# A change to a kernel

A Trainium2 kernel in raw Bass. Each change is traced through the code before it is run; then its result is given, and at the end why.

## The inputs

From the reference program:

~~~python
kernel_name = 'mk_adj_resnorm_d2_adj_r2_a6f018'
~~~

The reference program's inputs, by name, type and shape:

~~~text
x: float32 [16, 512, 128]
adj: float32 [512, 512]
L0_gnn_alpha_train: float32 [512]
L0_gnn_w: float32 [128, 128]
L0_gnn_d: float32 [128]
L0_gnn_fc_in_w: float32 [128, 128]
L0_gnn_fc_in_b: float32 [128]
L1_gnn_W1: float32 [256, 128]
L1_gnn_b1: float32 [256]
L1_gnn_g1: float32 [256]
L1_gnn_be1: float32 [256]
L1_gnn_W2: float32 [128, 256]
L1_gnn_b2: float32 [128]
L1_gnn_g2: float32 [128]
L1_gnn_be2: float32 [128]
~~~

## The kernel

This version passes the check below. Parts that the changes do not touch are left out, as marked.

~~~python
from contextlib import ExitStack
from math import comb
import concourse.bass as bass
from concourse import mybir
F32 = mybir.dt.float32
F16 = mybir.dt.float16
BF16 = mybir.dt.bfloat16
ALU = mybir.AluOpType
ACT = mybir.ActivationFunctionType
AX_X = mybir.AxisListType.X
EULER_STEPS = 8
DT = 1.0 / EULER_STEPS
EPS = 1e-5
X_SCALE = 2.0 ** 6
L_SCALE = 2.0 ** 10
C_SCALE = 2.0 ** 8
W_SCALE = 2.0 ** 8
def resnorm_kernel(nc, x, adj, alpha, w, d, fc_w, fc_b, W1, b1, g1, be1, W2, b2, g2, be2, out):
    B, N, D = x.shape
    H = W1.shape[0]
    P = 128
    T = N // P
    HT = H // P
    GB = 4
    G = B // GB
    K3 = 3
    COEFS = EULER_STEPS + 1
    CW = D + 1
    NB = 8
    assert D == P and GB * P == N == 512 and K3 * K3 == COEFS and T == 4
    U_WT = 0
    U_AT = U_WT + 1
    U_R = U_AT + T
# ... lines 34 to 36 left out
    at = U_W2 + 1
    U_M2, U_M3 = [], []
    U_POW = []
# ... lines 40 to 45 left out
    U_F = at
    at = U_F + K3
# ... lines 48 to 50 left out
    U_U = at
    U_G = U_U + 1
    U_C = U_G + 1
    U_M3.append(U_C + K3)
    U_DINV = U_M3[-1] + 1
    U_BIAS = U_DINV + 1
    SETUP = U_BIAS + T
    V_Y1 = 0
    V_Y2 = V_Y1 + GB
    V_S = V_Y2 + GB
    V_T1 = V_S + T * GB
    V_H = V_T1 + T
    V_AGG = V_H + T
    V_Z = V_AGG + GB
    PER = V_Z + GB * HT
    HALF = NB // 2
    assert PER % NB == HALF and SETUP % NB == HALF
    CONSTS = 6
    U_OUT = SETUP + G * PER
    U_FIN = U_OUT + B
    PAIRS = B // 2
    PLACES = NB // 2
    assert (SETUP + PER) % NB == 0
    assert PAIRS == 2 * PLACES
    PARTS = 3
    Z_SCALE = W_SCALE * X_SCALE
    ctx = ExitStack()
    with ctx:
        def sb(name, shape, dt=F32):
            return ctx.enter_context(nc.sbuf_tensor(name, shape, dt))
        def sem(name):
            return ctx.enter_context(nc.semaphore(name))
        banks = ctx.enter_context(nc.psum_tensor("banks", [P, NB, 512], F32))
        def bank(u, cols=512):
            return banks[:, u % NB, 0:cols]
        z_all = sb("z_all", [P, HT, B * N])
        x1_all = sb("x1_all", [P, G, 2, T, GB * D], F16)
# ... lines 88 to 93 left out
        s2_x1 = sb("s2_x1", [P, 2, T, GB, D], F16)
        coef = sb("coef", [P, K3, 2, K3 * D], F16)
        bias = sb("bias", [P, T, K3 * D])
        w1t = sb("w1t", [P, 2, H], F16)
        w2t = sb("w2t", [P, HT, D])
        ident = sb("ident", [P, P])
        ident16 = sb("ident16", [P, P], F16)
        ones = sb("ones", [P, P])
        sums16 = sb("sums16", [P, T, 2 * K3], F16)
        adiag = sb("adiag", [P, P])
        shift_col = sb("shift_col", [P, PARTS - 1])
        shift_parts = sb("shift_parts", [P, PARTS + 1], BF16)
        shift_rows = sb("shift_rows", [P, N], BF16)
        ones_bf = sb("ones_bf", [P, P], BF16)
        ident_bf = sb("ident_bf", [P, P], BF16)
        half = sb("half", [P, 2 * T])
        scratch = sb("scratch", [P, 16])
        stats = sb("stats", [P, T, 2 * T, 6])
        mv = sb("mv", [P, T, 2 * T, 2])
        var = sb("var", [P, T, 2 * T])
        neg_mean = sb("neg_mean", [P, T, 2 * T])
        rstd = sb("rstd", [P, T, 2 * T])
        shift = sb("shift", [P, T, 2 * T])
        stats1 = sb("stats1", [P, HT, B, 6])
# ... lines 118 to 130 left out
        def setup_view(cols):
            a = cursor[0]
            cursor[0] += cols
            assert cursor[0] <= HT * B * N
            return zf[:, a:a + cols]
# ... lines 136 to 145 left out
        w_t = setup_view(D)
        wd_t = setup_view(D)
        w1_sb = setup_view(HT * D).rearrange("p (h d) -> p h d", h=HT)
        w2_sb = setup_view(H)
        dinv_row = setup_view(N)
        g_rows = setup_view(K3 * D)
        u_rows = setup_view(N)
        bias_cols = setup_view(COEFS * 2)
        d_col = setup_view(2)
        y_full = s01[:, :, :, :].rearrange("p k t c -> p (k t c)").rearrange("p (q h n) -> p q h n", q=2, h=HT)
        y_fin = feats[:, 0:2].rearrange("p i b h n -> p (i b h n)").bitcast(F32).rearrange(
            "p (q j b c) -> p q j b c", q=PLACES, j=2, b=GB)
        adj_loaded = sem("adj_loaded")
        w_loaded = sem("w_loaded")
        alpha_loaded = sem("alpha_loaded")
        bn_loaded = sem("bn_loaded")
        small_loaded = sem("small_loaded")
        x_loaded = sem("x_loaded")
        consts_ready = sem("consts_ready")
        ident16_ready = sem("ident16_ready")
        matmuls_done = sem("matmuls_done")
        bank_read = sem("bank_read")
# ... lines 168 to 191 left out
        ln_rstd = sem("ln_rstd")
        ln_shift = sem("ln_shift")
        x1_ready = sem("x1_ready")
        x1_hi = sem("x1_hi")
        x1_lo = sem("x1_lo")
        bn_var = sem("bn_var")
        bn_rstd = sem("bn_rstd")
        affine_ready = sem("affine_ready")
        y_full_ready = sem("y_full_ready")
        o_saved = sem("o_saved")
        fin_stats = sem("fin_stats")
        fin_mv = sem("fin_mv")
        fin_var = sem("fin_var")
        fin_rstd = sem("fin_rstd")
        fin_shift = sem("fin_shift")
        fin_act = sem("fin_act")
        last_pair_ready = sem("last_pair_ready")
        x1_saved = sem("x1_saved")
        gain_ready = sem("gain_ready")
        parts_ready = sem("parts_ready")
        parts_in_rows = sem("parts_in_rows")
        rows_ready = sem("rows_ready")
        stored = [sem(f"stored{q}") for q in range(PLACES)]
        x_tiled = x.rearrange("b (t p) d -> b p t d", p=P)
        out_tiled = out.rearrange("(g b) (t p) d -> g t p b d", b=GB, p=P)
        ctx.enter_context(nc.allow_non_contiguous_dma("columns of parameters"))
        block = ctx.enter_context(nc.Block())
        @block.sync
        def _(sp):
# ... lines 221 to 232 left out
            def transpose_x():
                sp.dma_start(x_feats.rearrange("p h t b n -> p (h t b) n"),
                             x_nodes[:, :, :, :, :].rearrange("p h t b d -> p (h t b d)"),
                             transpose=True).then_inc(x_transposed, 16)
            def save_x1(g):
                sp.wait_ge(x1_lo, g * T + T)
                sp.dma_start(x1_all[:, g].rearrange("p h t c -> p (h t c)"),
                             s2_x1[:, :, :, :, :].rearrange("p h t b d -> p (h t b d)")).then_inc(x1_saved, 16)
# ... lines 241 to 255 left out
            for q in range(PLACES):
                sp.wait_ge(stored[q], 32 * (PAIRS // PLACES))
        ROWS = 2 * GB
        FIN_STEPS = [(q, (0, ROWS)) for q in range(PLACES - 1)] + [(PLACES - 1, (0, GB)), (PLACES - 1, (GB, ROWS))]
        @block.gpsimd
        def _(pool):
            pool.memset(ident[:], 0.0).then_inc(consts_ready, 1)
            pool.memset(ones[:], 1.0).then_inc(consts_ready, 1)
            pool.memset(half[:], -0.5).then_inc(consts_ready, 1)
            pool.wait_ge(consts_ready, 1)
            pool.affine_select(out=ident[:], in_=ident[:], compare_op=ALU.not_equal, fill=1.0, base=0,
                               pattern=[[-1, P]], channel_multiplier=1).then_inc(consts_ready, 1)
            pool.memset(sums16[:], 0.0).then_inc(consts_ready, 1)
            pool.wait_ge(consts_ready, 5)
            pool.memset(sums16[:, :, 2:3], 1.0).then_inc(consts_ready, 1)
            pool.memset(ones_bf[:], 1.0)
            for t in range(T):
                pool.wait_ge(l_hi, t + 1)
                pool.tensor_tensor(l_split[:, 1, t, :], l_sb[:, t, :], l_split[:, 0, t, :],
                                   ALU.subtract).then_inc(l_lo, 1)
            pool.wait_ge(deg_ready, 1)
            pool.tensor_tensor(small[:, 6, :], small[:, 5, :], half[:, 0:T], ALU.pow).then_inc(dinv_ready, 1)
            def layernorm_columns(q, n, rows, var_ready, rstd_ready, shift_ready):
                a, e = rows
                pool.wait_ge(var_ready, n + 1)
                pool.tensor_tensor(rstd[:, q, a:e], var[:, q, a:e], half[:, a:e],
                                   ALU.pow).then_inc(rstd_ready, 1)
                pool.wait_ge(rstd_ready, n + 1)
                pool.tensor_tensor(shift[:, q, a:e], neg_mean[:, q, a:e], rstd[:, q, a:e],
                                   ALU.mult).then_inc(shift_ready, 1)
            def x1_low(t, n):
                pool.wait_ge(x1_hi, n + 1)
                pool.tensor_tensor(s2_x1[:, 1, t].rearrange("p b d -> p (b d)"), s01[:, 0, t],
                                   s2_x1[:, 0, t].rearrange("p b d -> p (b d)"), ALU.subtract).then_inc(x1_lo, 1)
            with pool.Fori(0, G) as g:
                for t in range(T):
# ... lines 292 to 294 left out
                x1_low(T - 1, g * T + T - 1)
            pool.wait_ge(bn_var, 1)
            pool.tensor_tensor(bnw[:, 1, :], bnw[:, 0, :], half[:, 0:HT], ALU.pow).then_inc(bn_rstd, 1)
            pool.wait_ge(bn_var, 2)
            pool.tensor_tensor(bnw[:, 1, 0:1], bnw[:, 0, 0:1], half[:, 0:1], ALU.pow).then_inc(bn_rstd, 1)
            with pool.Fori(0, PAIRS // PLACES) as k:
                for n, (q, rows) in enumerate(FIN_STEPS):
# ... lines 302 to 305 left out
        ACT_SETUP = len(act_reads)
# ... lines 307 to 309 left out
        ACT_PER = len(act_nth_v)
        row_sum, col_sum, degree, dinv, diag_sum = (small[:, n, :] for n in (4, 7, 5, 6, 1))
        X_HALVES = (slice(0, T // 2), slice(T // 2, T))
        def carry_act(n):
            nc.scalar.activation(scratch[:, n:n + 1], half[:, 0:1], ACT.Copy)
        def carry_dve(n):
            nc.vector.memset(scratch[:, n:n + 1], 0.0)
        @block.scalar
        def _(act):
# ... lines 319 to 324 left out
            def x_high():
                for ts in X_HALVES:
                    act.activation(x_nodes[:, 0, ts], x_raw[:, ts], ACT.Copy, scale=X_SCALE).then_inc(x_hi, 1)
            def take(u, dst, scale=1.0, cols=512):
                act.wait_ge(matmuls_done, u + 1)
                act.activation(dst, bank(u, cols), ACT.Copy, scale=scale).then_inc(act_read, 1)
# ... lines 331 to 351 left out
            def group(g, last):
                u0 = g * PER + SETUP
                def hi_of(v, dst, scale):
                    act.wait_ge(matmuls_done, u0 + (v + 1))
                    act.activation(dst, bank(SETUP + v), ACT.Copy, scale=scale).then_inc(act_read, 1)
                for b in range(GB):
                    hi_of(V_Y1 + b, feats[:, 1, b, 0, :], 1.0 / L_SCALE)
                for b in range(GB):
                    hi_of(V_Y2 + b, feats[:, 2, b, 0, :], 1.0 / L_SCALE)
                for t in range(T):
                    act.wait_ge(bank_read, u0 + (V_S + t * GB + GB))
                    act.activation(s2_x1[:, 0, t], s2[:, t % 2, :].rearrange("p (b d) -> p b d", b=GB),
                                   ACT.Copy).then_inc(s2_hi, 1)
                for t in range(T):
                    act.wait_ge(bank_read, u0 + (V_T1 + t + 1))
                    act.activation(t1[:, 0, t, :], s01[:, 1, t, :], ACT.Copy).then_inc(t1_hi, 1)
                for t in range(T):
                    act.wait_ge(ln_shift, g * T + (t + 1))
                    for b in range(GB):
                        row = s01[:, 0, t, b * D:(b + 1) * D]
                        ins = act.activation(row, row, ACT.Identity, scale=rstd[:, t, b:b + 1],
                                             bias=shift[:, t, b:b + 1])
                    ins.then_inc(x1_ready, 1)
                    act.wait_ge(x1_ready, g * T + (t + 1))
                    act.activation(s2_x1[:, 0, t], s01[:, 0, t, :].rearrange("p (b d) -> p b d", b=GB),
                                   ACT.Copy).then_inc(x1_hi, 1)
                if not last:
                    act.wait_ge(x_loaded, g * (16 * GB) + 32 * GB)
                    x_high()
                for b in range(GB):
                    hi_of(V_AGG + b, agg[:, b, 0, :], 1.0 / L_SCALE)
                for b in range(GB):
                    for h in range(HT):
                        act.wait_ge(bank_read if last else matmuls_done, u0 + (V_Z + b * HT + h + 1))
                        act.activation(z_all[:, h, bass.ds(g * (GB * N) + b * N, N)], bank(SETUP + V_Z + b * HT + h),
                                       ACT.Copy).then_inc(act_read, 1)
                act.wait_ge(x1_saved, g * 16 + 16)
                carry_act(2)
# ... lines 390 to 392 left out
            def relu(k, q, h, cols):
                at = bass.ds((k * 2 + q) * (2 * N) + cols[0], cols[1] - cols[0])
                return act.activation(y_full[:, q, h, cols[0]:cols[1]], z_all[:, h, at], ACT.Relu,
                                      scale=bnw[:, 4, h:h + 1], bias=bnw[:, 5, h:h + 1])
            def hidden(k, q, first):
                if not first:
                    act.wait_ge(matmuls_done, k * 4 + (U_OUT + 2 * q - 2))
                    carry_act(q)
                for h in range(HT):
                    relu(k, q, h, (0, 2 * N)).then_inc(y_full_ready, 2)
            def save_out(k, q):
                act.wait_ge(bank_read, k * 4 + (U_OUT + 2 * q + 2))
                carry_act(3 + q)
                act.activation(z_all[:, 0, bass.ds((k * 2 + q) * (2 * N), 2 * N)],
                               banks[:, HALF + 2 * q:HALF + 2 * q + 2, :].rearrange("p b n -> p (b n)"),
                               ACT.Copy).then_inc(o_saved, 1)
            act.wait_ge(act_read, ACT_SETUP + G * ACT_PER)
            act.wait_ge(affine_ready, 1)
            for b in range(2):
                for h in range(HT):
                    relu(0, 0, h, (b * N, (b + 1) * N)).then_inc(y_full_ready, 1)
            hidden(0, 1, True)
            with act.Fori(1, PAIRS // 2) as k:
                for q in range(2):
                    save_out(k - 1, q)
                    hidden(k, q, False)
            for q in range(2):
                save_out(PAIRS // 2 - 1, q)
            def last_layernorm(k, q, first):
                if not first:
                    act.wait_ge(stored[q], k * 32)
                own = max(n for n, step in enumerate(FIN_STEPS) if step[0] == q)
                act.wait_ge(fin_shift, k * len(FIN_STEPS) + own + 1)
                for n in range(ROWS):
                    j, b = n // GB, n % GB
                    ins = act.activation(y_fin[:, q, j, b], banks[:, 2 * q + j, b * D:(b + 1) * D], ACT.Identity,
                                         scale=rstd[:, q, n:n + 1], bias=shift[:, q, n:n + 1])
                ins.then_inc(fin_act, 1)
            for q in range(PLACES):
                last_layernorm(0, q, True)
# ... lines 433 to 438 left out
        def _(dve):
            steps = [0]
            def step(ins):
                steps[0] += 1
                ins.then_inc(dve_step, 1)
                dve.wait_ge(dve_step, steps[0])
            a_col, c_col = small[:, 2, :], small[:, 3, :]
            dve.wait_ge(consts_ready, CONSTS)
            for j in range(EULER_STEPS):
                dve.tensor_scalar(forced[:, j, 0:D], ident[:], DT if j else DT + 1.0, None, ALU.mult)
            dve.memset(forced[:, :, D:CW], 0.0)
            dve.tensor_copy(ident_bf[:], ident[:])
            dve.tensor_copy(ident16[:], ident[:]).then_inc(ident16_ready, 1)
            dve.wait_ge(w_loaded, 32)
            dve.tensor_scalar(d_col[:, 1:2], d_col[:, 0:1], 0.0, 1.0, ALU.max, ALU.min)
            dve.wait_ge(exp_done, 1)
            step(dve.tensor_scalar(a_col, small[:, 1, :], 1.0, None, ALU.add))
            step(dve.reciprocal(c_col, a_col))
            step(dve.tensor_scalar(a_col, c_col, 0.5 * DT * L_SCALE, None, ALU.mult))
            step(dve.tensor_scalar(c_col, a_col, -1.0, (1.0 - DT) * L_SCALE, ALU.mult, ALU.add))
            dve.wait_ge(matmuls_done, U_WT + 1)
            dve.tensor_copy(w_t, bank(U_WT, D))
            dve.tensor_scalar(wd_t, bank(U_WT, D), d_col[:, 1:2], None, ALU.mult).then_inc(bank_read, 1)
            dve.wait_ge(adj_loaded, 16)
            for t in range(T):
                step(dve.tensor_scalar(l_sb[:, t, :], adj_sb[:, t, :], a_col[:, t:t + 1], None, ALU.mult))
                block_t = l_sb[:, t, t * P:(t + 1) * P]
                dve.scalar_tensor_tensor(block_t, ident[:], c_col[:, t:t + 1], block_t,
                                         ALU.mult, ALU.add).then_inc(l_ready, 1)
            dve.wait_ge(l_ready, T)
            for t in range(T):
                dve.wait_ge(act_read, act_nth[U_AT + t])
                dve.memset(scratch[:, 8 + t:9 + t], 0.0).then_inc(bank_read, 1)
            dve.wait_ge(matmuls_done, U_R + 1)
            dve.tensor_scalar(r_pow[:, 0:D], bank(U_R, D), DT, None, ALU.mult).then_inc(bank_read, 1)
            def lo_of(u, dst, scale=1.0, cols=512):
                dve.wait_ge(act_read, act_nth[u])
                dve.scalar_tensor_tensor(dst[1], bank(u, cols), scale, dst[0], ALU.mult,
                                         ALU.subtract).then_inc(bank_read, 1)
            for t in range(T):
                lo_of(U_M1 + t, (m_pow[:, 0, 0, t, :], m_pow[:, 0, 1, t, :]))
# ... lines 480 to 497 left out
            def dinv_blocks():
                dve.wait_ge(dinv_ready, 1)
                for t in range(T):
                    last = dve.tensor_scalar(dinv_diag[:, t, :], ident[:], dinv[:, t:t + 1], None, ALU.mult)
                last.then_inc(diag_ready, 1)
                for t in range(T):
                    block_t = at_sb[:, t, t * P:(t + 1) * P]
                    last = dve.tensor_tensor(block_t, block_t, ident[:], ALU.add)
                step(last)
            def x_low(g):
                for n, ts in enumerate(X_HALVES):
                    dve.wait_ge(x_hi, g * 2 + (n + 1))
                    last = dve.scalar_tensor_tensor(x_nodes[:, 1, ts].rearrange("p t b d -> p (t b d)"),
                                                    x_raw[:, ts].rearrange("p t b d -> p (t b d)"), X_SCALE,
                                                    x_nodes[:, 0, ts].rearrange("p t b d -> p (t b d)"),
                                                    ALU.mult, ALU.subtract)
                last.then_inc(x_lo, 1)
            def power(t, p, u):
                lo_of(u, (m_pow[:, p, 0, t, :], m_pow[:, p, 1, t, :]), 1.0 / L_SCALE)
            def r_powers(n):
                dve.wait_ge(matmuls_done, U_POW[n] + 1)
                dve.tensor_copy(r_pow[:, (1 << n) * D:(2 << n) * D],
                                bank(U_POW[n], (1 << n) * D)).then_inc(bank_read, 1)
            def force(i):
                for j in range(EULER_STEPS - i):
                    last = dve.scalar_tensor_tensor(forced[:, j, 0:D], r_pow[:, (i - 1) * D:i * D], DT * comb(i + j, j),
                                                    forced[:, j, 0:D], ALU.mult, ALU.add)
                step(last)
# ... lines 526 to 552 left out
            dve.tensor_copy(bias_cols.rearrange("p (j n) -> p j n", n=2),
                            coef_t[:, :, D:CW].broadcast_to((P, COEFS, 2))).then_inc(coefs_ready, 1)
            power(0, 2, U_M3[0])
            dinv_blocks()
# ... lines 557 to 560 left out
            dve.tensor_scalar(u_rows[0:2 * K3, :], banks[0:2 * K3, U_U % NB, :], 1.0 / L_SCALE, ident[0:2 * K3, 0:1],
                              ALU.mult, ALU.add).then_inc(bank_read, 1)
            dve.wait_ge(matmuls_done, U_G + 1)
            dve.tensor_copy(g_rows[0:2 * K3, :], banks[0:2 * K3, U_G % NB, 0:K3 * D]).then_inc(bank_read, 1)
            for i in range(K3):
                lo_of(U_C + i, (coef[:, i, 0, :], coef[:, i, 1, :]), C_SCALE, K3 * D)
            power(3, 2, U_M3[3])
            dve.wait_ge(matmuls_done, U_DINV + 1)
            dve.tensor_scalar(dinv_row, bank(U_DINV), L_SCALE, None, ALU.mult).then_inc(bank_read, 1)
            for t in range(T):
                dve.wait_ge(matmuls_done, U_BIAS + t + 1)
                dve.tensor_scalar(bias[:, t, :], bank(U_BIAS + t, K3 * D), X_SCALE, None,
                                  ALU.mult).then_inc(bank_read, 1)
            dve.wait_ge(bn_loaded, 16 * 6)
            for n, (gain, shift) in enumerate(((bn_in[:, 1, :], bn_in[:, 2, :]), (bn_in2[:, 1:2], bn_in2[:, 2:3]))):
                for k, (v, scale) in enumerate(((gain, X_SCALE / Z_SCALE), (gain, X_SCALE), (shift, X_SCALE))):
                    last = dve.tensor_scalar(bn_const[:, n, k, 0:v.shape[1]], v, scale, None, ALU.mult)
            step(last)
            dve.wait_ge(bank_read, SETUP)
            for t in range(T):
                dve.scalar_tensor_tensor(at_sb[:, t, :], at_sb[:, t, :], dinv[:, t:t + 1], dinv_row,
                                         ALU.mult, ALU.mult).then_inc(ahat_f32, 1)
            for t in range(T):
                dve.wait_ge(ahat_hi, t + 1)
                dve.tensor_tensor(ahat[:, 1, t, :], at_sb[:, t, :], ahat[:, 0, t, :],
                                  ALU.subtract).then_inc(ahat_lo, 1)
            def group(g, last):
                u0 = g * PER + SETUP
                a0 = g * ACT_PER + ACT_SETUP
                def low(v, hi, lo, scale):
                    dve.wait_ge(act_read, a0 + act_nth_v[v])
                    dve.scalar_tensor_tensor(lo, bank(SETUP + v), scale, hi, ALU.mult,
                                             ALU.subtract).then_inc(bank_read, 1)
                for b in range(GB):
                    low(V_Y1 + b, feats[:, 1, b, 0, :], feats[:, 1, b, 1, :], 1.0 / L_SCALE)
                for b in range(GB):
                    low(V_Y2 + b, feats[:, 2, b, 0, :], feats[:, 2, b, 1, :], 1.0 / L_SCALE)
                def s2_low(t):
                    dve.wait_ge(s2_hi, g * T + (t + 1))
                    dve.tensor_tensor(s2_x1[:, 1, t].rearrange("p b d -> p (b d)"), s2[:, t % 2, :],
                                      s2_x1[:, 0, t].rearrange("p b d -> p (b d)"), ALU.subtract).then_inc(s2_lo, 1)
                for t in range(T):
                    if t >= 2:
                        dve.wait_ge(s2_lo, g * T + (t - 1))
                    for b in range(GB):
# ... lines 606 to 612 left out
                        dve.scalar_tensor_tensor(s2[:, t % 2, b * D:(b + 1) * D], ps[:, 2 * D:3 * D], 1.0 / C_SCALE,
                                                 bias[:, t, 2 * D:3 * D], ALU.mult, ALU.add).then_inc(bank_read, 1)
                        if t and b == 1:
                            s2_low(t - 1)
# ... lines 617 to 623 left out
                for t in range(T):
                    dve.wait_ge(matmuls_done, u0 + (V_H + t + 1))
                    dve.scalar_tensor_tensor(s01[:, 0, t, :], bank(SETUP + V_H + t), 1.0 / L_SCALE, s01[:, 0, t, :],
                                             ALU.mult, ALU.add).then_inc(bank_read, 1)
                    dve.wait_ge(bank_read, u0 + (V_H + t + 1))
                    for b in range(GB):
# ... lines 630 to 638 left out
                    dve.tensor_scalar(var[:, t, 0:GB], mv[:, t, 0:GB, 1], X_SCALE ** -2, EPS,
                                      ALU.mult, ALU.add).then_inc(ln_var, 1)
                if not last:
                    x_low(g + 1)
# ... lines 643 to 655 left out
            def affine(bn, n, mean, var, bias_in):
                c = [bnw[:, k, 0:n] for k in range(6)]
                gain_z, gain, shift = (bn_const[:, bn - 1, k, 0:n] for k in range(3))
                dve.tensor_scalar(c[0], var, Z_SCALE ** -2, EPS, ALU.mult, ALU.add).then_inc(bn_var, 1)
                step(dve.scalar_tensor_tensor(c[2], mean, 1.0 / Z_SCALE, bias_in, ALU.mult, ALU.add))
                step(dve.tensor_tensor(c[2], bias_in, c[2], ALU.subtract))
                step(dve.tensor_tensor(c[3], c[2], gain, ALU.mult))
                dve.wait_ge(bn_rstd, bn)
                dve.tensor_tensor(c[4], gain_z, c[1], ALU.mult)
                step(dve.tensor_tensor(c[5], c[3], c[1], ALU.mult))
                dve.tensor_tensor(c[5], c[5], shift, ALU.add).then_inc(affine_ready, 1)
            dve.wait_ge(bank_read, U_OUT)
            for h in range(HT):
                last = dve.bn_aggr(bnmv[:, h, :], stats1[:, h].rearrange("p b s -> p (b s)"))
            step(last)
            affine(1, HT, bnmv[:, :, 0], bnmv[:, :, 1], bn_in[:, 0, :])
            with dve.Fori(0, G) as g:
                for b in range(GB):
                    dve.wait_ge(matmuls_done, g * GB + (U_OUT + b + 1))
                    dve.bn_stats(stats2[:, g * GB + b, :], banks[:, HALF + b, :]).then_inc(bank_read, 1)
            dve.wait_ge(bank_read, U_FIN)
            step(dve.bn_aggr(bnmv[:, 0, :], stats2[:, :, :].rearrange("p b s -> p (b s)")))
            affine(2, 1, bnmv[:, 0, 0:1], bnmv[:, 0, 1:2], bn_in2[:, 0:1])
            gain2, shift2 = bnw[:, 4, 0:1], bnw[:, 5, 0:1]
            dve.wait_ge(affine_ready, 2)
            dve.tensor_scalar(adiag[:], ident[:], gain2, None, ALU.mult).then_inc(gain_ready, 1)
            left = shift2
            for n in range(PARTS):
                ins = dve.tensor_copy(shift_parts[:, n:n + 1], left)
                if n == PARTS - 1:
                    ins.then_inc(parts_ready, 1)
                else:
                    step(ins)
                    less = shift_col[:, n:n + 1]
                    step(dve.tensor_tensor(less, left, shift_parts[:, n:n + 1], ALU.subtract))
                    left = less
            dve.wait_ge(parts_in_rows, 1)
            dve.tensor_copy(shift_rows[0:PARTS, :], banks[0:PARTS, NB - 1, :]).then_inc(rows_ready, 1)
            with dve.Fori(0, PAIRS // PLACES) as k:
                for i, (q, (a, e)) in enumerate(FIN_STEPS):
                    done = k * len(FIN_STEPS) + (i + 1)
                    for n in range(a, e):
                        j, b = n // GB, n % GB
                        if b == 0:
                            dve.wait_ge(matmuls_done, k * NB + (U_FIN + 2 * q + j + 1))
                        final = dve.bn_stats(stats[:, q, n, :], banks[:, 2 * q + j, b * D:(b + 1) * D])
                    final.then_inc(fin_stats, 1)
                    dve.wait_ge(fin_stats, done)
                    carry_dve(GB + i)
                    for n in range(a, e):
                        final = dve.bn_aggr(mv[:, q, n, :], stats[:, q, n, :])
                    final.then_inc(fin_mv, 1)
                    dve.wait_ge(fin_mv, done)
                    dve.tensor_scalar(neg_mean[:, q, a:e], mv[:, q, a:e, 0], -1.0, None, ALU.mult)
                    dve.tensor_scalar(var[:, q, a:e], mv[:, q, a:e, 1], EPS * X_SCALE ** 2, None,
                                      ALU.add).then_inc(fin_var, 1)
            q = PLACES - 1
            dve.wait_ge(stored[q], 32)
            for j in range(2):
                dve.wait_ge(fin_rstd, 2 * len(FIN_STEPS) - 1 + j)
                for b in range(GB):
                    n = j * GB + b
                    last = dve.tensor_scalar(y_fin[:, q, j, b], banks[:, 2 * q + j, b * D:(b + 1) * D],
                                             mv[:, q, n, 0:1], rstd[:, q, n:n + 1], ALU.subtract, ALU.mult)
                last.then_inc(last_pair_ready, 1)
        @block.tensor
        def _(pe):
            def free(u):
                if u >= NB:
                    pe.wait_ge(bank_read, u - NB + 1)
            def product(dst, sta, mov, first, last):
                pe.matmul(dst, sta[0], mov[0], start=first, stop=False)
                pe.matmul(dst, sta[0], mov[1], start=False, stop=False)
                return pe.matmul(dst, sta[1], mov[0], start=False, stop=last)
            def parts(f):
                return f(0), f(1)
            pe.wait_ge(consts_ready, CONSTS)
            pe.wait_ge(w_loaded, 32)
            pe.transpose(bank(U_WT, D), w_sb, ident[:]).then_inc(matmuls_done, 1)
            pe.wait_ge(adj_loaded, 16)
            for m in range(T):
                free(U_AT + m)
                for t in range(T):
                    mm = pe.transpose(bank(U_AT + m)[:, t * P:(t + 1) * P], adj_sb[:, t, m * P:(m + 1) * P], ident[:])
                mm.then_inc(matmuls_done, 1)
            pe.wait_ge(bank_read, U_WT + 1)
            pe.matmul(bank(U_R, D), wd_t, w_t, start=True, stop=True).then_inc(matmuls_done, 1)
            for m in range(T):
                free(U_M1 + m)
                for t in range(T):
                    if m == 0:
                        pe.wait_ge(l_ready, t + 1)
                    mm = pe.transpose(bank(U_M1 + m)[:, t * P:(t + 1) * P], l_sb[:, t, m * P:(m + 1) * P], ident[:])
                mm.then_inc(matmuls_done, 1)
            pe.wait_ge(small_loaded, 16 * 4)
            free(U_W1)
# ... lines 752 to 758 left out
            def r_powers(n):
                free(U_POW[n])
                pe.wait_ge(bank_read, (U_POW[n - 1] if n else U_R) + 1)
                pe.matmul(bank(U_POW[n], (1 << n) * D), r_pow[:, ((1 << n) - 1) * D:(1 << n) * D],
                          r_pow[:, 0:(1 << n) * D], start=True, stop=True).then_inc(matmuls_done, 1)
            def power(m, p, u):
                free(u)
                if p == 2 and m == 0:
                    pe.wait_ge(bank_read, U_M2[T - 1] + 1)
                for k in range(T):
                    if p == 1 and m == 0:
                        pe.wait_ge(l_lo, k + 1)
                        pe.wait_ge(bank_read, U_M1 + k + 1)
                    mm = product(bank(u), parts(lambda h: l_split[:, h, k, m * P:(m + 1) * P]),
                                 parts(lambda h: m_pow[:, p - 1, h, k, :]), k == 0, k == T - 1)
                mm.then_inc(matmuls_done, 1)
# ... lines 775 to 817 left out
            def group(g):
                u0 = g * PER + SETUP
                def free_v(v):
                    pe.wait_ge(bank_read, u0 + (v - (HALF if v < HALF else NB) + 1))
                pe.wait_ge(x_lo, g + 1)
                for p, v0 in ((0, V_Y1), (1, V_Y2)):
                    for b in range(GB):
                        free_v(v0 + b)
                        for t in range(T):
                            mm = product(bank(SETUP + v0 + b), parts(lambda h: x_nodes[:, h, t, b, :]),
                                         parts(lambda h: m_pow[:, p, h, t, :]), t == 0, t == T - 1)
                        mm.then_inc(matmuls_done, 1)
                pe.wait_ge(x_transposed, g * 16 + 16)
                for t in range(T):
                    for b in range(GB):
                        v = V_S + t * GB + b
                        pe.wait_ge(bank_read, u0 + max(v - NB + 1, V_Y2 + b + 1))
                        for i in range(K3):
                            mm = product(bank(SETUP + v, K3 * D),
                                         parts(lambda h: feats[:, i, b, h, t * P:(t + 1) * P] if i else
                                               x_feats[:, h, t, b, :]),
                                         parts(lambda h: coef[:, i, h, :]), i == 0, i == K3 - 1)
                        mm.then_inc(matmuls_done, 1)
                for v0, mov, ready in ((V_T1, lambda h, k: s2_x1[:, h, k].rearrange("p b d -> p (b d)"), s2_lo),
                                       (V_H, lambda h, k: t1[:, h, k, :], t1_lo)):
                    for t, ks in ((0, range(T - 1)), (1, (0,)), (0, (T - 1,)), (1, range(1, T)),
                                  (2, range(T)), (3, range(T))):
                        if ks[0] == 0:
                            free_v(v0 + t)
                        for k in ks:
                            if t == 0:
                                pe.wait_ge(ready, g * T + (k + 1))
                            mm = product(bank(SETUP + v0 + t), parts(lambda h: m_pow[:, 2, h, k, t * P:(t + 1) * P]),
                                         parts(lambda h: mov(h, k)), k == 0, k == T - 1)
                        if k == T - 1:
                            mm.then_inc(matmuls_done, 1)
                pe.wait_ge(ahat_lo, T)
                for k in range(T - 1):
                    pe.wait_ge(x1_hi, g * T + (k + 1))
                    for b in range(GB):
                        if k == 0:
                            free_v(V_AGG + b)
                        for h in range(2):
                            pe.matmul(bank(SETUP + V_AGG + b), s2_x1[:, 0, k, b, :], ahat[:, h, k, :],
                                      start=(k == 0 and h == 0), stop=False)
                    pe.wait_ge(x1_lo, g * T + (k + 1))
                    for b in range(GB):
                        pe.matmul(bank(SETUP + V_AGG + b), s2_x1[:, 1, k, b, :], ahat[:, 0, k, :],
                                  start=False, stop=False)
                pe.wait_ge(x1_lo, g * T + T)
                for b in range(GB):
                    product(bank(SETUP + V_AGG + b), parts(lambda h: s2_x1[:, h, T - 1, b, :]),
                            parts(lambda h: ahat[:, h, T - 1, :]), False, True).then_inc(matmuls_done, 1)
                for b in range(GB):
                    for h1 in range(HT):
                        v = V_Z + b * HT + h1
                        pe.wait_ge(bank_read, u0 + max(v - NB + 1, V_AGG + b + 1))
                        product(bank(SETUP + v), parts(lambda h: w1t[:, h, h1 * P:(h1 + 1) * P]),
                                parts(lambda h: agg[:, b, h, :]), True, True).then_inc(matmuls_done, 1)
            with pe.Fori(0, G) as g:
                group(g)
            def residual(n, g, t):
                for h in range(2):
                    pe.matmul(banks[:, n, :], ident16[:], x1_all[:, g, h, t, :], start=(h == 0), stop=False)
            pe.wait_ge(x1_saved, 16)
            for n in range(T):
                pe.wait_ge(bank_read, U_OUT - NB + n + 1)
                pe.wait_ge(act_read, ACT_SETUP + G * ACT_PER - NB + n + 1)
                residual(n, 0, n)
            pe.wait_ge(bank_read, U_OUT)
            pe.wait_ge(act_read, ACT_SETUP + G * ACT_PER)
            def keep_warm(b, count):
                for _ in range(count):
                    pe.matmul(banks[:, b, :], ident16[:], ahat[:, 0, 0, :], start=True, stop=True)
            keep_warm(NB - 1, 9)
            def second_layer(g, first):
                for b in range(GB):
                    if b % 2 == 0 and not first:
                        pe.wait_ge(o_saved, g * 2 + (b // 2 - 1))
                    for h in range(HT):
                        if first and b < 2:
                            pe.wait_ge(y_full_ready, b * HT + h + 1)
                        elif b % 2 == 0:
                            pe.wait_ge(y_full_ready, g * (GB * HT) + (b * HT + 2 * (h + 1)))
                        mm = pe.matmul(banks[:, HALF + b, :], w2t[:, h, :],
                                       y_full[:, b // 2, h, b % 2 * N:(b % 2 + 1) * N],
                                       start=(h == 0), stop=(h == HT - 1))
                    mm.then_inc(matmuls_done, 1)
            second_layer(0, True)
            with pe.Fori(1, G) as g:
                second_layer(g, False)
            def add_out(n, g, t):
                dst = banks[:, n, :]
                for b in range(GB):
                    pe.matmul(dst[:, b * D:(b + 1) * D], z_all[:, 0, bass.ds(g * (GB * N) + b * N + t * P, P)],
                              adiag[:], start=False, stop=False)
            def add_shift(n):
                pe.matmul(banks[:, n, :], ones_bf[0:PARTS, :], shift_rows[0:PARTS, :], start=False,
                          stop=True).then_inc(matmuls_done, 1)
            pe.wait_ge(x1_saved, 16 * G)
            for n in range(T, NB - 1):
                if n % 2 == 0:
                    pe.wait_ge(o_saved, PAIRS - (NB - n) // 2 + 1)
                else:
                    keep_warm(n, 4)
                residual(n, 1, n - T)
            pe.wait_ge(gain_ready, 1)
            add_out(0, 0, 0)
            pe.wait_ge(parts_ready, 1)
            pe.matmul(banks[0:PARTS, NB - 1, :], shift_parts[:, 0:PARTS],
                      ident_bf[:].unsqueeze(1).broadcast_to((P, T, P)),
                      start=True, stop=True).then_inc(parts_in_rows, 1)
            add_out(1, 0, 1)
            pe.wait_ge(rows_ready, 1)
            add_shift(0)
            add_shift(1)
            for n in range(2, NB):
                if n == NB - 1:
                    residual(n, n // T, n % T)
                add_out(n, n // T, n % T)
                add_shift(n)
            for n in range(NB):
                if n % 2 == 0:
                    pe.wait_ge(fin_act, n // 2 + 1)
                g, t = divmod(NB + n, T)
                residual(n, g, t)
                add_out(n, g, t)
                add_shift(n)
_INS = ['x', 'adj', 'L0_gnn_alpha_train', 'L0_gnn_w', 'L0_gnn_d', 'L0_gnn_fc_in_w', 'L0_gnn_fc_in_b',
        'L1_gnn_W1', 'L1_gnn_b1', 'L1_gnn_g1', 'L1_gnn_be1', 'L1_gnn_W2', 'L1_gnn_b2', 'L1_gnn_g2', 'L1_gnn_be2']
def kernel(**inputs):
# ... lines 949 to 953 left out
    for name in _INS:
        a = _np.ascontiguousarray(inputs[name])
        arrays[f"in_{name}"] = a
        args.append(nc.dram_tensor(f"in_{name}", a.shape, mybir.dt.from_np(a.dtype), kind="ExternalInput").ap())
    out = nc.dram_tensor("out_0", arrays["in_x"].shape, F32, kind="ExternalOutput").ap()
# ... lines 959 to 962 left out
~~~

## The check

Each version is built for the chip and then run in the instruction-level simulator with its race detector on. The run must end, and the outputs must be finite and agree with the reference within bounds. A version can fail by a data race, a semaphore race, a deadlock, NaN or inf, wrong values, a read of memory that it has not written, or a refusal by the build. The simulator fills memory that was never written with NaN and refuses most reads of bytes that still belong to an earlier tile.

## Change 1, to the kernel above

~~~diff
--- before.py
+++ after.py
@@ -15,6 +15,7 @@
 L_SCALE = 2.0 ** 10
 C_SCALE = 2.0 ** 8
 W_SCALE = 2.0 ** 8
+G_SCALE = 2.0 ** 4
 def resnorm_kernel(nc, x, adj, alpha, w, d, fc_w, fc_b, W1, b1, g1, be1, W2, b2, g2, be2, out):
     B, N, D = x.shape
     H = W1.shape[0]
@@ -72,7 +73,6 @@
     PLACES = NB // 2
     assert (SETUP + PER) % NB == 0
     assert PAIRS == 2 * PLACES
-    PARTS = 3
     Z_SCALE = W_SCALE * X_SCALE
     ctx = ExitStack()
     with ctx:
@@ -100,12 +100,12 @@
         ident16 = sb("ident16", [P, P], F16)
         ones = sb("ones", [P, P])
         sums16 = sb("sums16", [P, T, 2 * K3], F16)
-        adiag = sb("adiag", [P, P])
-        shift_col = sb("shift_col", [P, PARTS - 1])
-        shift_parts = sb("shift_parts", [P, PARTS + 1], BF16)
-        shift_rows = sb("shift_rows", [P, N], BF16)
-        ones_bf = sb("ones_bf", [P, P], BF16)
-        ident_bf = sb("ident_bf", [P, P], BF16)
+        gain_diag = sb("gain_diag", [P, 2, P], F16)
+        shift_diag = sb("shift_diag", [P, 2, P], F16)
+        shift_rows = sb("shift_rows", [P, N], F16)
+        scaled_ident = sb("scaled_ident", [P, P], F16)
+        scaled_ones = sb("scaled_ones", [P, P], F16)
+        pick = sb("pick", [P, 2, 2], F16)
         half = sb("half", [P, 2 * T])
         scratch = sb("scratch", [P, 16])
         stats = sb("stats", [P, T, 2 * T, 6])
@@ -152,6 +152,7 @@
         u_rows = setup_view(N)
         bias_cols = setup_view(COEFS * 2)
         d_col = setup_view(2)
+        o_split = z_all[:, 0, :].bitcast(F16).rearrange("p (c h n) -> p c h n", c=PAIRS, h=2)
         y_full = s01[:, :, :, :].rearrange("p k t c -> p (k t c)").rearrange("p (q h n) -> p q h n", q=2, h=HT)
         y_fin = feats[:, 0:2].rearrange("p i b h n -> p (i b h n)").bitcast(F32).rearrange(
             "p (q j b c) -> p q j b c", q=PLACES, j=2, b=GB)
@@ -198,6 +199,7 @@
         bn_rstd = sem("bn_rstd")
         affine_ready = sem("affine_ready")
         y_full_ready = sem("y_full_ready")
+        o_hi = sem("o_hi")
         o_saved = sem("o_saved")
         fin_stats = sem("fin_stats")
         fin_mv = sem("fin_mv")
@@ -208,7 +210,7 @@
         last_pair_ready = sem("last_pair_ready")
         x1_saved = sem("x1_saved")
         gain_ready = sem("gain_ready")
-        parts_ready = sem("parts_ready")
+        shift_ready = sem("shift_ready")
         parts_in_rows = sem("parts_in_rows")
         rows_ready = sem("rows_ready")
         stored = [sem(f"stored{q}") for q in range(PLACES)]
@@ -268,7 +270,6 @@
             pool.memset(sums16[:], 0.0).then_inc(consts_ready, 1)
             pool.wait_ge(consts_ready, 5)
             pool.memset(sums16[:, :, 2:3], 1.0).then_inc(consts_ready, 1)
-            pool.memset(ones_bf[:], 1.0)
             for t in range(T):
                 pool.wait_ge(l_hi, t + 1)
                 pool.tensor_tensor(l_split[:, 1, t, :], l_sb[:, t, :], l_split[:, 0, t, :],
@@ -401,11 +402,11 @@
                 for h in range(HT):
                     relu(k, q, h, (0, 2 * N)).then_inc(y_full_ready, 2)
             def save_out(k, q):
-                act.wait_ge(bank_read, k * 4 + (U_OUT + 2 * q + 2))
+                act.wait_ge(matmuls_done, k * 4 + (U_OUT + 2 * q + 2))
                 carry_act(3 + q)
-                act.activation(z_all[:, 0, bass.ds((k * 2 + q) * (2 * N), 2 * N)],
+                act.activation(o_split[:, bass.ds(k * 2 + q, 1), 0, :].rearrange("p c n -> p (c n)"),
                                banks[:, HALF + 2 * q:HALF + 2 * q + 2, :].rearrange("p b n -> p (b n)"),
-                               ACT.Copy).then_inc(o_saved, 1)
+                               ACT.Copy, scale=X_SCALE / Z_SCALE).then_inc(o_hi, 1)
             act.wait_ge(act_read, ACT_SETUP + G * ACT_PER)
             act.wait_ge(affine_ready, 1)
             for b in range(2):
@@ -418,6 +419,8 @@
                     hidden(k, q, False)
             for q in range(2):
                 save_out(PAIRS // 2 - 1, q)
+            act.wait_ge(parts_in_rows, 1)
+            act.activation(shift_rows[0:2, :], banks[0:2, NB - 3, :], ACT.Copy).then_inc(rows_ready, 1)
             def last_layernorm(k, q, first):
                 if not first:
                     act.wait_ge(stored[q], k * 32)
@@ -447,7 +450,11 @@
             for j in range(EULER_STEPS):
                 dve.tensor_scalar(forced[:, j, 0:D], ident[:], DT if j else DT + 1.0, None, ALU.mult)
             dve.memset(forced[:, :, D:CW], 0.0)
-            dve.tensor_copy(ident_bf[:], ident[:])
+            dve.tensor_scalar(scaled_ident[:], ident[:], G_SCALE, None, ALU.mult)
+            dve.memset(scaled_ones[:], G_SCALE)
+            step(dve.memset(pick[:], 0.0))
+            for h in range(2):
+                dve.memset(pick[:, h, h:h + 1], 1.0)
             dve.tensor_copy(ident16[:], ident[:]).then_inc(ident16_ready, 1)
             dve.wait_ge(w_loaded, 32)
             dve.tensor_scalar(d_col[:, 1:2], d_col[:, 0:1], 0.0, 1.0, ALU.max, ALU.min)
@@ -573,7 +580,7 @@
                                   ALU.mult).then_inc(bank_read, 1)
             dve.wait_ge(bn_loaded, 16 * 6)
             for n, (gain, shift) in enumerate(((bn_in[:, 1, :], bn_in[:, 2, :]), (bn_in2[:, 1:2], bn_in2[:, 2:3]))):
-                for k, (v, scale) in enumerate(((gain, X_SCALE / Z_SCALE), (gain, X_SCALE), (shift, X_SCALE))):
+                for k, (v, scale) in enumerate(((gain, (X_SCALE / Z_SCALE, G_SCALE)[n]), (gain, X_SCALE), (shift, X_SCALE))):
                     last = dve.tensor_scalar(bn_const[:, n, k, 0:v.shape[1]], v, scale, None, ALU.mult)
             step(last)
             dve.wait_ge(bank_read, SETUP)
@@ -663,34 +670,45 @@
                 dve.wait_ge(bn_rstd, bn)
                 dve.tensor_tensor(c[4], gain_z, c[1], ALU.mult)
                 step(dve.tensor_tensor(c[5], c[3], c[1], ALU.mult))
-                dve.tensor_tensor(c[5], c[5], shift, ALU.add).then_inc(affine_ready, 1)
+                if bn == 2:
+                    dve.tensor_scalar(gain_diag[:, 0, :], ident[:], c[4], None, ALU.mult)
+                step(dve.tensor_tensor(c[5], c[5], shift, ALU.add))
             dve.wait_ge(bank_read, U_OUT)
             for h in range(HT):
                 last = dve.bn_aggr(bnmv[:, h, :], stats1[:, h].rearrange("p b s -> p (b s)"))
             step(last)
             affine(1, HT, bnmv[:, :, 0], bnmv[:, :, 1], bn_in[:, 0, :])
-            with dve.Fori(0, G) as g:
-                for b in range(GB):
+            carry_dve(5)
+            dve.memset(scratch[:, 6:7], 0.0).then_inc(affine_ready, 1)
+            def out_low(g, q):
+                dve.wait_ge(o_hi, g * 2 + (q + 1))
+                carry_dve(GB + q)
+                at = bass.ds(g * 2 + q, 1)
+                dve.scalar_tensor_tensor(o_split[:, at, 1, :].rearrange("p c n -> p (c n)"),
+                                         banks[:, HALF + 2 * q:HALF + 2 * q + 2, :].rearrange("p b n -> p (b n)"),
+                                         X_SCALE / Z_SCALE, o_split[:, at, 0, :].rearrange("p c n -> p (c n)"),
+                                         ALU.mult, ALU.subtract).then_inc(o_saved, 1)
+            def out_stats(g, q):
+                for b in (2 * q, 2 * q + 1):
                     dve.wait_ge(matmuls_done, g * GB + (U_OUT + b + 1))
                     dve.bn_stats(stats2[:, g * GB + b, :], banks[:, HALF + b, :]).then_inc(bank_read, 1)
+            with dve.Fori(0, G - 1) as g:
+                for q in range(2):
+                    out_stats(g, q)
+                    out_low(g, q)
+            out_stats(G - 1, 0)
+            out_low(G - 1, 0)
+            out_stats(G - 1, 1)
             dve.wait_ge(bank_read, U_FIN)
             step(dve.bn_aggr(bnmv[:, 0, :], stats2[:, :, :].rearrange("p b s -> p (b s)")))
             affine(2, 1, bnmv[:, 0, 0:1], bnmv[:, 0, 1:2], bn_in2[:, 0:1])
             gain2, shift2 = bnw[:, 4, 0:1], bnw[:, 5, 0:1]
-            dve.wait_ge(affine_ready, 2)
-            dve.tensor_scalar(adiag[:], ident[:], gain2, None, ALU.mult).then_inc(gain_ready, 1)
-            left = shift2
-            for n in range(PARTS):
-                ins = dve.tensor_copy(shift_parts[:, n:n + 1], left)
-                if n == PARTS - 1:
-                    ins.then_inc(parts_ready, 1)
-                else:
-                    step(ins)
-                    less = shift_col[:, n:n + 1]
-                    step(dve.tensor_tensor(less, left, shift_parts[:, n:n + 1], ALU.subtract))
-                    left = less
-            dve.wait_ge(parts_in_rows, 1)
-            dve.tensor_copy(shift_rows[0:PARTS, :], banks[0:PARTS, NB - 1, :]).then_inc(rows_ready, 1)
+            dve.scalar_tensor_tensor(gain_diag[:, 1, :], ident[:], gain2, gain_diag[:, 0, :], ALU.mult,
+                                     ALU.subtract).then_inc(gain_ready, 1)
+            step(dve.tensor_scalar(shift_diag[:, 0, :], ident[:], shift2, None, ALU.mult))
+            dve.scalar_tensor_tensor(shift_diag[:, 1, :], ident[:], shift2, shift_diag[:, 0, :], ALU.mult,
+                                     ALU.subtract).then_inc(shift_ready, 1)
+            out_low(G - 1, 1)
             with dve.Fori(0, PAIRS // PLACES) as k:
                 for i, (q, (a, e)) in enumerate(FIN_STEPS):
                     done = k * len(FIN_STEPS) + (i + 1)
@@ -707,7 +725,7 @@
                     final.then_inc(fin_mv, 1)
                     dve.wait_ge(fin_mv, done)
                     dve.tensor_scalar(neg_mean[:, q, a:e], mv[:, q, a:e, 0], -1.0, None, ALU.mult)
-                    dve.tensor_scalar(var[:, q, a:e], mv[:, q, a:e, 1], EPS * X_SCALE ** 2, None,
+                    dve.tensor_scalar(var[:, q, a:e], mv[:, q, a:e, 1], EPS * (G_SCALE * X_SCALE) ** 2, None,
                                       ALU.add).then_inc(fin_var, 1)
             q = PLACES - 1
             dve.wait_ge(stored[q], 32)
@@ -878,7 +896,7 @@
                 group(g)
             def residual(n, g, t):
                 for h in range(2):
-                    pe.matmul(banks[:, n, :], ident16[:], x1_all[:, g, h, t, :], start=(h == 0), stop=False)
+                    pe.matmul(banks[:, n, :], scaled_ident[:], x1_all[:, g, h, t, :], start=(h == 0), stop=False)
             pe.wait_ge(x1_saved, 16)
             for n in range(T):
                 pe.wait_ge(bank_read, U_OUT - NB + n + 1)
@@ -907,34 +925,43 @@
             with pe.Fori(1, G) as g:
                 second_layer(g, False)
             def add_out(n, g, t):
-                dst = banks[:, n, :]
-                for b in range(GB):
-                    pe.matmul(dst[:, b * D:(b + 1) * D], z_all[:, 0, bass.ds(g * (GB * N) + b * N + t * P, P)],
-                              adiag[:], start=False, stop=False)
+                for b in range(GB):
+                    dst = banks[:, n, b * D:(b + 1) * D]
+                    c, at = g * 2 + b // 2, b % 2 * N + t * P
+                    hi, lo = (o_split[:, c, h, at:at + P] for h in range(2))
+                    pe.matmul(dst, hi, gain_diag[:, 0, :], start=False, stop=False)
+                    pe.matmul(dst, hi, gain_diag[:, 1, :], start=False, stop=False)
+                    pe.matmul(dst, lo, gain_diag[:, 0, :], start=False, stop=False)
+            def shift_wide(h):
+                return shift_diag[:, h, :].unsqueeze(1).broadcast_to((P, T, P))
+            def add_shift_wide(n):
+                for h in range(2):
+                    mm = pe.matmul(banks[:, n, :], scaled_ones[:], shift_wide(h), start=False, stop=h == 1)
+                mm.then_inc(matmuls_done, 1)
             def add_shift(n):
-                pe.matmul(banks[:, n, :], ones_bf[0:PARTS, :], shift_rows[0:PARTS, :], start=False,
+                pe.matmul(banks[:, n, :], scaled_ones[0:2, :], shift_rows[0:2, :], start=False,
                           stop=True).then_inc(matmuls_done, 1)
             pe.wait_ge(x1_saved, 16 * G)
-            for n in range(T, NB - 1):
-                if n % 2 == 0:
-                    pe.wait_ge(o_saved, PAIRS - (NB - n) // 2 + 1)
-                else:
-                    keep_warm(n, 4)
-                residual(n, 1, n - T)
+            pe.wait_ge(o_saved, PAIRS - 1)
+            residual(T, 1, 0)
+            keep_warm(NB - 3, 5)
             pe.wait_ge(gain_ready, 1)
             add_out(0, 0, 0)
-            pe.wait_ge(parts_ready, 1)
-            pe.matmul(banks[0:PARTS, NB - 1, :], shift_parts[:, 0:PARTS],
-                      ident_bf[:].unsqueeze(1).broadcast_to((P, T, P)),
-                      start=True, stop=True).then_inc(parts_in_rows, 1)
+            pe.wait_ge(shift_ready, 1)
+            add_shift_wide(0)
+            for h in range(2):
+                mm = pe.matmul(banks[0:2, NB - 3, :], pick[:, h, :], shift_wide(h), start=(h == 0), stop=(h == 1))
+            mm.then_inc(parts_in_rows, 1)
             add_out(1, 0, 1)
-            pe.wait_ge(rows_ready, 1)
-            add_shift(0)
-            add_shift(1)
+            add_shift_wide(1)
             for n in range(2, NB):
-                if n == NB - 1:
+                if n == NB - 2:
+                    pe.wait_ge(o_saved, PAIRS)
+                if n > T:
                     residual(n, n // T, n % T)
                 add_out(n, n // T, n % T)
+                if n == 2:
+                    pe.wait_ge(rows_ready, 1)
                 add_shift(n)
             for n in range(NB):
                 if n % 2 == 0:
~~~

### Trace

1. Hunks in order.
 - `G_SCALE = 16` is added and `PARTS` removed.
 - `adiag`, `shift_col`, `shift_parts`, `ones_bf` and `ident_bf` give way to fp16 `gain_diag`, `shift_diag`, `scaled_ident`, `scaled_ones` and `pick`; `shift_rows` becomes fp16.
 - `o_split` is an fp16 view of `z_all[:, 0]`.
 - Semaphores: `o_hi` is new, and `shift_ready` replaces `parts_ready`.
 - Pool loses the `ones_bf` memset.
 - ACT: `save_out` now waits on `matmuls_done`, writes the hi half and increments `o_hi`. ACT also copies `shift_rows` from bank 5.
 - DVE setup builds the constants, and the gain constant for n=1 becomes `G_SCALE`.
 - `affine` steps its last op. `affine_ready` moves to a scratch memset.
 - `out_low` and `out_stats` replace the stats loop. The diagonals are built, and EPS is rescaled.
 - PE: residual uses `scaled_ident`, `add_out` is three fp16 products, and the shift and tail order is rewritten.

2. Shapes of the view. PLACES=4 and PAIRS=8, so B=16, G=4, N=512. `z_all[:, 0, :]` holds 8192 fp32, which is 16384 fp16 and splits as c=8, h=2, n=1024. Chunk c covers exactly the bytes of fp32 columns c*1024..c*1024+1023. The old z chunk c, h=0 is read by `relu` for pair c. `save_out` of pair c comes later on ACT and behind `matmuls_done`, which itself needed `y_full_ready` from those relus. The in-place reuse is ordered by the line `act.wait_ge(matmuls_done, k * 4 + (U_OUT + 2 * q + 2))`.

3. Scales. The bank holds o*Z_SCALE, and o_split holds o*X_SCALE in hi and lo. c[4] = gain*G_SCALE*rstd, so `add_out` gives G*X*o*gain*rstd. The residual is x1*X times 16. c[5] carries X_SCALE and meets `scaled_ones` = 16. Variance therefore carries (G*X)^2, matching the new EPS line. Dropping lo*lo is a small term. No scale fault.

4. New constants. `pick` is zeroed under `step`, then `pick[:, h, h:h+1]` is set to 1. `ident16_ready` and later increments sit after these DVE writes. The matmul with `pick[:, h, :]` puts the column sum of `shift_diag[:, h]` in row h, adding 0 to the other row; start at h=0, stop at h=1. `shift_rows[0:2]` is written by ACT behind `parts_in_rows` and read behind `rows_ready`. Every operand is fp16 and the outputs are fp32 PSUM of at most 512 columns. These are legal.

5. `affine_ready`. For bn=1, c[5] completes under `step`, then `carry_dve(5)` and a memset of column 6 increment it to 1. ACT waits for 1. Nothing waits for 2 any more. For bn=2, c[4] is written before the stepped c[5] product, and gain_diag hi is read after that step. gain_diag lo reads gain_diag hi after the stepped c[5] add. Closed.

6. Tail banks. `pe.wait_ge(o_saved, PAIRS - 1)` asks for 7, meaning out_low(3,0) is finished, so banks 4 and 5 are free for residual(4) and keep_warm(5). Banks 6 and 7 are still read by out_low(3,1), and `if n == NB - 2: pe.wait_ge(o_saved, PAIRS)` protects them. Bank 5 is refilled at n=5, after `rows_ready` at n=2. No cycle: out_low(3,1) needs only `o_hi` 8, which ACT gives before waiting for `parts_in_rows`.

7. Second-layer trips. PE g=0 fills banks 4..7, giving U_OUT+1..U_OUT+4, with waits only on `y_full_ready`. At g=1, b=0 waits `o_saved` 1, and b=2 waits 2. `o_saved` now comes from DVE's out_low, which follows ACT's `o_hi` and DVE's own bn_stats. Overwriting a bank is ordered behind both readers.

8. Are the two readers ordered with each other? The old `save_out` waited on `bank_read`, after bn_stats of both banks. Now `save_out(0,0)` waits `matmuls_done` ≥ U_OUT+2 and reads banks 4 and 5 on ACT. DVE's `out_stats(0,0)` waits U_OUT+1 for bank 4 and U_OUT+2 for bank 5, then reads each with `bn_stats`. No wait links `bn_stats` of bank 5 with the activation: both start on the same value. The Trainium skill's PSUM page says ACT and DVE on one bank and quadrant collide, reads against reads included. At q=1, banks 6 and 7 are the same, and so again for g=1..3. `out_low` does wait for `o_hi`, but that does not order the two `bn_stats` issued before it.

9. The scratch columns. ACT's `carry_act(3 + q)` writes columns 3 and 4. DVE's new `carry_dve(GB + q)` writes columns 4 and 5. Column 4 is shared. For g=0, DVE writes it in out_low(0,0) after `o_hi` ≥ 1. ACT writes it in save_out(0,1) after `matmuls_done` ≥ U_OUT+4. Is there an edge from DVE to ACT? PE's g=0 pass waits only on `y_full_ready`, and hidden(1,0) waits U_OUT+2, so neither passes through DVE. An edge from ACT to DVE would need `o_hi` ≥ 2, which out_low(0,0) does not ask for. Two engines write the same bytes unordered. In the older code `carry_dve(GB + i)` came only after `o_saved` had passed through PE, so the shared column was harmless there. At g=1 the pair out_low(1,0) and save_out(1,1) repeats this.

10. Weighing. Deadlock, values, space and coverage of new names close. The bank overlap of step 8 is met first, as soon as U_OUT+2 is reached, and the write-write pair on scratch column 4 follows shortly. Both belong to the same class, and the second does not depend on how read-against-read is treated. The forecast is a race between ACT and DVE in the second layer's output phase.

Verdict before the run: it fails with a data race (chance of passing: 14 in 100).

### Result

The version failed with a data race.

~~~text
PsumBankConflict: PSUM bank conflict (core 0): Activation READ(banks) and the earlier DVE READ(banks) both use PSUM bank 4, partitions 0-31, and nothing orders them: the earlier instruction is DVE instruction #601 and engine Activation is only synchronized with DVE instructions through #600.
Prior Instruction I-1564 : DVE BNStats out=[dt.float32@stats2_set:R[DVE_tmp_1569][[96, 128], [1, 6]]] in=[dt.float32@banks_set+2048:[[4096, 128], [1, 512]]]  update:S[bank_read]++1
Current Instruction I-659 : ACT Activation out=[dt.float16@z_all_set:R[Activation_tmp_657][[32768, 128], [1, 1024]]] in=[dt.float32@banks_set+2048:[[4096, 128], [1, 1024]], 0, 0.00390625, 0] func=ActivationFunctionType.Copy  update:S[o_hi]++1
~~~

## Trying a fix

Step 8 found it: DVE `bn_stats` (#601, `bank_read`) and ACT's `save_out` (`o_hi`) both read bank 4, ordered only through #600. Restoring the wait on `bank_read` orders every such pair; it also orders column 4 of step 9, since `out_stats(g, 1)` follows `out_low(g, 0)`.

~~~diff
--- before.py
+++ after.py
@@ -403,5 +403,5 @@
                     relu(k, q, h, (0, 2 * N)).then_inc(y_full_ready, 2)
             def save_out(k, q):
-                act.wait_ge(matmuls_done, k * 4 + (U_OUT + 2 * q + 2))
+                act.wait_ge(bank_read, k * 4 + (U_OUT + 2 * q + 2))
                 carry_act(3 + q)
                 act.activation(o_split[:, bass.ds(k * 2 + q, 1), 0, :].rearrange("p c n -> p (c n)"),
~~~

Each `out_stats(g, q)` raises `bank_read` to exactly the awaited count before `out_low` waits on `o_hi`, so no cycle arises, the last pair included: `save_out(3, 1)` needs U_OUT + 16, which is U_FIN. ACT's write of scratch column 4 then follows DVE's, and DVE's next one follows `o_hi`. What remains is a fault in the rewritten tail, or a numerical bound, that the early stop hid; the orderings and scales recount cleanly. Chance of passing: 85 in 100.

The patched version passed the check.

The pass confirms that the restored wait removes the bank conflict and that no fault hidden behind it fails the check; the patched version was not run on a chip. The patch cures the fault and takes back one line of the change. It gives up the overlap of ACT's hi copy with DVE's statistics on the same two banks, which was itself the hazard.

## Why change 1 failed

The deciding rule stands on the Trainium skill's PSUM page: two engines on one bank and quadrant must be ordered, reads against reads included. Before the change, `save_out` waited for `bank_read`, which DVE raises only as each statistics read completes. That page reports `PSUM_COLLISION` and mostly wrong data for colliding readers, so on a chip overlapping reads would put the results at risk; this kernel was not run on a chip.

The trace in hindsight. The forecast was right, and step 8 decided it. It spells out the missing edge only for `bn_stats` of bank 5; the message names bank 4, which the same ACT read covers. Step 5 says "gain_diag hi is read after that step", but there it is written, from c[4]; its read as an input comes later.

Step 9's second fault, scratch column 4, agrees with the code: `carry_act(3 + q)` at q=1 and `carry_dve(GB + q)` at q=0 both give 4. The message does not name it. The patched version lacks it: `save_out(0, 1)` waits for `bank_read` U_OUT+4, reached by DVE statistics issued after `out_low(0, 0)`. The patched version's pass settles the remaining tail-bank and deadlock doubts for the simulator only.

To carry over. When a PSUM reader's wait is moved from another reader's semaphore to the matmul's, list every engine that reads the same bank and check that an edge still orders each pair of reads from different engines, because two engines that read one bank and quadrant at once also collide.
